# A change to a kernel

A Trainium2 kernel in raw Bass. Each change is traced through the code before it is run; then its result is given, and at the end why.

## The inputs

From the reference program:

~~~python
kernel_name = 'mk_xattn_ffn_d1_seqx_r8_09ea27'
~~~

The reference program's inputs, by name, type and shape:

~~~text
x: float32 [16, 64, 256]
ctx_2048: float32 [16, 64, 256]
L0_xattn_w: float32 [256]
L0_xattn_u: float32 [256]
L0_ffn_gate_w: float32 [256, 32]
L0_ffn_w_gate: float32 [32, 256, 96]
L0_ffn_w_up: float32 [32, 256, 96]
L0_ffn_w_down: float32 [32, 96, 256]
~~~

## The kernel

This version passes the check below. Parts that the changes do not touch are left out, as marked.

~~~python
from contextlib import ExitStack
import concourse.bass as bass
from concourse import mybir
F32 = mybir.dt.float32
F32R = mybir.dt.float32r
BF16 = mybir.dt.bfloat16
ALU = mybir.AluOpType
ACT = mybir.ActivationFunctionType
AX = mybir.AxisListType
P = 128
TOP = 8
EPS = 1e-5
LIMIT = 60.0
class Chain:
    def __init__(self, engine, sem):
        self.engine, self.sem, self.count, self.turn = engine, sem, 0, None
    def add(self, instruction):
        self.count += 1
        instruction.then_inc(self.sem, 1)
        return self.count if self.turn is None else self.turn * self.per_turn + self.count
    def wait(self, value):
        self.engine.wait_ge(self.sem, value)
    def link(self, instruction):
        self.wait(self.add(instruction))
    def enter(self, turn, per_turn):
        self.turn, self.per_turn, self.entered = turn, per_turn, self.count
    def leave(self, turns):
        assert self.count - self.entered == self.per_turn, (self.count - self.entered, self.per_turn)
        self.count += (turns - 1) * self.per_turn
        self.turn = None
class Unit:
    def __init__(self, n, tile, tiles, slot, norms, capped, by_log=False):
        self.n, self.tile, self.tiles, self.slot = n, tile, tiles, slot
        self.first_norm, self.second_norm = norms or (None, None)
        self.capped = capped
        self.by_log = by_log
    def norm_slot(self, norm):
        return 3 if self.slot == 2 and norm is self.second_norm else self.slot
def program(nc, x, ctx_in, decay, bonus, gate_w, w_gate, w_up, w_down, out):
    NB, S, C = x.shape
    E, _, INTER = w_gate.shape
    T = NB * S
    TILES = T // P
    HALF = T // 2
    HT = TILES // 2
    KT = C // P
    BPT = P // S
    NT = 2
    CAP = 2 * (T * TOP // E)
    FT = E * INTER // P
    EG = 4
    GT = EG * INTER // P
    GF = EG * INTER
    QI = P // EG
    GROUPS = E // EG
    assert GT * P == GF and GT * QI == INTER and CAP >= HALF and KT == 2 and GROUPS % 2 == 0
    PART = KT * GF
# ... lines 58 to 64 left out
    with ExitStack() as stack:
        def sb(name, shape, dt=F32):
            return stack.enter_context(nc.sbuf_tensor(name, shape, dt))
        def sem(name):
            return stack.enter_context(nc.semaphore(name))
# ... lines 70 to 73 left out
        earlier = sb("earlier", [P, P], BF16)
# ... lines 75 to 100 left out
        def sets(name, shape, dt=F32):
            return [sb(f"{name}{i}", shape(n), dt) for i, n in enumerate((NT, NT, 1))]
        def norm_sets(name, shape):
            return [sb(f"{name}{i}", shape(n)) for i, n in enumerate((NT, NT, 1, 1))]
        PAIRS = BPT * KT
# ... lines 106 to 122 left out
        wlo = [sb(f"wlo{i}", [P, 3, PART], F32R) for i in range(2)]
        s_sb = sb("s_sb", [P, HALF])
        t1_sb = sb("t1_sb", [P, HALF])
        t_sb = sb("t_sb", [P, HALF])
        t_hi = [sb(f"t_hi{i}", [P, HALF], F32R) for i in range(2)]
        t_lo = [sb(f"t_lo{i}", [P, HALF], F32R) for i in range(2)]
        bank = [stack.enter_context(nc.psum_tensor(f"bank{i}", [P, 512], F32)) for i in range(8)]
        y_ps, w_ps = bank[0:2], bank[4]
        ring = (bank[2], bank[3], bank[6])
        def g_ps(k):
            return ring[2 * k % 3]
        def u_ps(k):
            return ring[(2 * k + 1) % 3]
        first_x1_ps = bank[4][:].rearrange("p (t c) -> p t c", c=C)
        k_ps = [bank[2], bank[5], bank[5]]
        mixed_ps = k_ps
        v_ps = [bank[3], bank[7], bank[5][:, 256:512]]
        h_ps = [bank[0], bank[7], bank[7]]
        logits_ps = [bank[1][:, 0:NT * E], bank[1][:, 0:NT * E], bank[7][:, 256:256 + E]]
        terms_ps = [bank[1][:, 128:128 + NT * 2 * E], bank[1][:, 128:128 + NT * 2 * E], bank[7][:, 448:448 + 2 * E]]
        first_counts_ps = bank[7][:, 0:E]
        ranks_ps = bank[7][:, 288:288 + 2 * E]
        parts_ps = [*(bank[7][:, 256:256 + NT * P // 2].bitcast(BF16) for _ in range(2)),
                    bank[7][:, 384:384 + P // 2].bitcast(BF16)]
        def pairs(ps, n):
            return ps[:, 0:n * PAIRS * S].rearrange("p (b s) -> p b s", s=S)
        den_ps = [pairs(ps, n) for ps, n in zip(k_ps, (NT, NT, 1))]
        num_ps = [pairs(ps, n) for ps, n in zip(v_ps, (NT, NT, 1))]
        wts = [ps.rearrange("p (n e) -> p n e", e=E) for ps in logits_ps]
        rest = [first_rest, first_rest, bank[7][:, 448:448 + E].rearrange("p (n e) -> p n e", e=E)]
        replaced = [ps.rearrange("p (n e) -> p n e", e=E) for ps in
                    (bank[1][:, 64:64 + NT * E], bank[1][:, 64:64 + NT * E], bank[7][:, 480:480 + E])]
        def y_tile(t):
            return y_ps[t // NT][:, t % NT * C:(t % NT + 1) * C]
# ... lines 157 to 177 left out
        w_turned, g_ready, u_ready, down_done = sem("w_turned"), sem("g_ready"), sem("u_ready"), sem("down_done")
        s_ready, t1_ready, t_ready, t_hi_ready, t_lo_ready = sem("s_ready"), sem("t1_ready"), sem("t_ready"), sem("t_hi_ready"), sem("t_lo_ready")
        y_ready, out_ready = sem("y_ready"), sem("out_ready")
        first_units = [Unit(n, NT * n, NT, n, (n, n + 2), False, by_log=True) for n in range(2)]
        first, second = first_units
        first_routed, second_routed = (Unit(n, NT * n, NT, n, None, False) for n in range(2))
        LATER = range(2, 2 + HT)
        def later(n):
            return Unit(n, n + 2, 1, 2, (n * 2, n * 2 + 1), True)
        def cycle(it, k):
            n, at = divmod((it - 1) * TURN_STEPS + k, CYCLE)
            n += LATER[0]
            return at, later(n), later_routed(n), later(n + 1) if n + 1 in LATER else None
        def later_routed(n):
            return Unit(n, n + 2, 1, 2, None, True)
        TURNS = GROUPS // 2
        TURN_STEPS = 2 * GT
        PASSES = (0, 1)
        WHOLE = (None,)
        FIRST_STEPS = GROUPS * GT + TURN_STEPS
        ALL_STEPS = FIRST_STEPS + GROUPS * GT
        FIRST_SPREADS = GROUPS + 2
        CYCLE = 5
        def steps_before(half, it):
            if half:
                return it * TURN_STEPS + FIRST_STEPS
            return it * TURN_STEPS + TURN_STEPS if it else 0
        def spreads_before(half, it):
            if half:
                return it * 2 + FIRST_SPREADS
            return it * 2 + 2 if it else 0
        def steps_of_last_user(half, it, ahead):
            return it * TURN_STEPS + ((FIRST_STEPS if half else TURN_STEPS) + (ahead - 1) * GT)
        def pair_before(half, it):
            return it + half * (TURNS - 1)
        def first_group(half, it):
            return (TURNS - 1 - it) * 2 if half else it * 2
        def columns(p):
            return slice(0, HALF if p is None else NT * P)
        def tokens_of(half, p):
            return slice(half * HALF + (p or 0) * NT * P, half * HALF + (HALF if p is None else (p + 1) * NT * P))
        def raw_parts(slot, part):
            r = raw[slot][:, part, :]
            if part < 2:
                return r.rearrange("p (n j q) -> p j n q", j=GT, q=QI)
            return r
        def split_view(w, slot, part):
            v = w[slot][:, part, :]
            if part < 2:
                return v.rearrange("p (j n q) -> p j n q", j=GT, q=QI)
            return v
        def up_weight(w, slot, part, k, j):
            at = (j * KT + k) * P
            return w[slot][:, part, at:at + P]
        def down_weight(w, slot, j):
            return w[slot][:, 2, j * C:(j + 1) * C]
        block = stack.enter_context(nc.Block())
        @block.sync
        def _(sp):
# ... lines 237 to 239 left out
            sp.dma_start(x_sb[:, HT:, :], xt[:, HT:, :]).then_inc(x_landed[2], 16)
            def load(slot, group):
                experts = bass.ds(group * EG, EG)
                for part, w in ((0, wg_dram), (1, wu_dram)):
                    sp.dma_start(raw[slot][:, part, :].rearrange("p (k e i) -> p k e i", k=KT, e=EG),
                                 w[:, :, experts, :]).then_inc(raw_landed[slot], 16)
                for j in range(GT):
                    sp.dma_start(raw[slot][:, 2, j * C:(j + 1) * C], wd_dram[experts, :, j, :]).then_inc(raw_landed[slot], 16)
# ... lines 248 to 250 left out
            def load_context(n):
                sp.wait_ge(v_turned, n)
                sp.dma_start(ctx_tile[:], ct[:, bass.ds(n + 2, 1), :]).then_inc(tile_landed, 16)
            def reload(half, slot, it):
                done = pair_before(half, it) * 6 + (slot + 1) * 3
                sp.wait_ge(w_hi_ready, done)
                sp.wait_ge(w_lo_ready, done)
                load(slot, first_group(half, it + 1) + slot)
# ... lines 259 to 270 left out
        def _(pool):
# ... lines 272 to 291 left out
            pool.memset(neg_half[:], -0.5).then_inc(consts_ready, 1)
            def split_low(slot, part, group, users_done=None):
                pool.wait_ge(w_hi_ready, group * 3 + part + 1)
                if users_done is not None:
                    pool.wait_ge(down_done, users_done + 2)
                pool.tensor_tensor(split_view(wlo, slot, part), raw_parts(slot, part),
                                   split_view(whi, slot, part).bitcast(F32), ALU.subtract).then_inc(w_lo_ready, 1)
            pool.wait_ge(consts_ready, 2)
            def power(u, norm):
                pool.wait_ge(var_ready, norm + 1)
                row = u.norm_slot(norm)
                chain.link(pool.tensor_tensor(rstd[row][:], var[row][:], neg_half[:, 0:u.tiles], ALU.pow))
                pool.tensor_tensor(offset[row][:], neg_mean[row][:], rstd[row][:], ALU.mult).then_inc(rstd_ready, 1)
            def keep_low(u):
                pool.wait_ge(h_lo_ready, u.n + 1)
                pool.tensor_copy(h_lo[:, :, bass.ds(u.tile * P, P)], tile_lo[:].bitcast(F32)).then_inc(h_lo_kept, 1)
# ... lines 308 to 317 left out
            def product_low(n, k, p):
                pool.wait_ge(t_hi_ready, n + 2)
                pool.wait_ge(down_done, n + 1)
                c = columns(p)
                pool.tensor_tensor(t_lo[k % 2][:, c], t_sb[:, c], t_hi[k % 2][:, c].bitcast(F32), ALU.subtract).then_inc(t_lo_ready, 1)
            def turn(half, it, passes, beside={}, split=(1, 2), leave_last=False, tiles=None):
                for p in passes:
                    for k in range(TURN_STEPS):
                        if tiles:
                            tiles[0](it, k)
                        if not (leave_last and k == TURN_STEPS - 1):
                            product_low(steps_before(half, it) + (p or 0) * TURN_STEPS + k, k, p)
                        for stage in beside.get((p or 0, k), []):
                            stage()
                        if tiles:
                            tiles[1](it, k)
                        ahead = k // GT + 1
                        if ahead in split and p in (None, ahead - 1):
                            split_low(ahead % 2, k % GT, pair_before(half, it) * 2 + ahead, steps_of_last_user(half, it, ahead))
            third = later(2)
            turn(0, 0, PASSES, {(0, 0): [lambda: power(second, second.second_norm)],
                                (0, 2): [lambda: power(third, third.first_norm)]}, split=(2,))
            def tiles_beside(it, k):
                at, back, _, front = cycle(it, k)
                if at == 0:
                    power(back, back.second_norm)
                    if front:
                        power(front, front.first_norm)
            def tiles_before(it, k):
                at, back, _, _ = cycle(it, k)
                if at == 2:
                    keep_low(back)
            for it in range(1, TURNS):
                turn(0, it, WHOLE, tiles=(tiles_before, tiles_beside), split=(1, 2) if it < TURNS - 1 else (1,))
            turn(1, 0, WHOLE, split=(2,))
            with pool.Fori(1, TURNS - 1) as it:
                turn(1, it, WHOLE)
            turn(1, TURNS - 1, WHOLE, split=(1,), leave_last=True)
        @block.scalar
        def _(act):
# ... lines 358 to 365 left out
            def decay_factors(n, table):
                act.wait_ge(small_landed, 32)
                act.wait_ge(zeroed, 1)
                for k in range(KT):
                    rows = table[:, k * n * BPT:(k + 1) * n * BPT, 1:]
                    nc.scalar.activation(rows, rows, ACT.Exp, bias=decay_sb[:, k:k + 1]).then_inc(factors_ready, 1)
            def bonus_gain():
                act.wait_ge(shift_ready, 1)
                nc.scalar.activation(gain[:], near[:], ACT.Exp).then_inc(factors_ready, 1)
            def exps(u):
                act.wait_ge(k_turned if u.slot < 2 else v_turned, u.n + 1)
                per = u.tiles * BPT
                for to in (keys[u.slot], den_ps[u.slot]):
                    for k in range(KT):
                        rows = slice(k * per, (k + 1) * per)
                        last = nc.scalar.activation(to[:, rows, :], den_ps[u.slot][:, rows, :], ACT.Exp, bias=shift[:, k:k + 1])
                    if to is keys[u.slot]:
                        last.then_inc(weights_ready, 1)
                last.then_inc(keys_ready, 1)
            def norm_apply(u, src, ready, norm):
                act.wait_ge(rstd_ready, norm + 1)
                row = u.norm_slot(norm)
                for t in range(u.tiles):
                    tile = u.tile + t
                    last = nc.scalar.activation(normed[row][:, t, :], src[:, bass.ds(tile, 1), :] if u.slot == 2 else src[:, tile, :],
                                                ACT.Identity, bias=offset[row][:, t:t + 1], scale=rstd[row][:, t:t + 1])
                last.then_inc(ready, 1)
            def norm_x(u):
                act.wait_ge(x_landed[u.slot], 32 if u.slot == 0 else 16)
                norm_apply(u, x_sb, k_normed, u.first_norm)
            def norm_h(u):
                norm_apply(u, first_x1_ps if u is first else x1, h_normed, u.second_norm)
            def keep_x1():
                act.wait_ge(var_ready, first.second_norm + 1)
                for t in range(NT):
                    last = nc.scalar.activation(x1[:, t, :].rearrange("p (c k) -> p c k", k=KT),
                                                first_x1_ps[:, t, :].rearrange("p (k c) -> p c k", k=KT), ACT.Copy)
                last.then_inc(x1_kept, 1)
            def begin_invert(u):
                act.wait_ge(den_ready, u.n + 1)
                chain.link(nc.scalar.activation(inv[u.slot][:], den_ps[u.slot], ACT.Ln))
            def end_invert(u):
                nc.scalar.activation(inv[u.slot][:], inv[u.slot][:], ACT.Exp, scale=-1.0).then_inc(inv_ready, 1)
            def spread_experts():
                act.wait_ge(consts_ready, 2)
                nc.scalar.activation(spread[:], expert3[:, :, None].to_broadcast([3 * E, E, QI]), ACT.Copy).then_inc(tables_ready, 1)
# ... lines 412 to 422 left out
            def route_exps(u):
                act.wait_ge(max_ready, u.n + 1)
                for t in range(u.tiles):
                    at = wts[u.slot][:, t, :]
                    last = nc.scalar.activation(at, at, ACT.Exp, bias=neg_max[u.slot][:, t:t + 1])
                last.then_inc(expd_ready, 1)
            def take_route(u):
                act.wait_ge(parts_turned, u.n + 1)
                cols = u.tiles * P
                fr = parts_ps[u.slot][0:3 * E, 0:cols]
                nc.scalar.activation(route[:, bass.ds(u.tile * P, cols)], fr, ACT.Copy).then_inc(route_ready, 1)
            def widen(u):
                act.wait_ge(mask_ready, u.n + 1)
                for t in range(u.tiles):
                    last = nc.scalar.activation(wide[u.slot][1][:, t], chosen[:, u.tile + t, EG:2 * EG, None].to_broadcast([P, EG, QI]), ACT.Copy)
                last.then_inc(widened, 1)
            def fetch_silu(n):
                act.wait_ge(silu_fetched, n + 1)
                nc.scalar.activation(table_out[:], table_in[:], ACT.Silu).then_inc(silu_fetched, 1)
            def split_high(slot, part, group, users_done=None):
                act.wait_ge(raw_landed[slot], group * 40 + (80 - slot * 40))
                if users_done is not None:
                    act.wait_ge(down_done, users_done + 2)
                nc.scalar.activation(split_view(whi, slot, part), raw_parts(slot, part), ACT.Copy).then_inc(w_hi_ready, 1)
# ... lines 447 to 461 left out
            norm_h(first)
            begin_invert(second)
            take_h(first)
            end_invert(second)
            for part in range(2):
                split_high(1, part, 1)
            route_exps(first_routed)
            def step(n, k, p, between=(), tiles=None, after=()):
                c = columns(p)
                act.wait_ge(g_ready, n + 1)
                act.wait_ge(t1_ready, n + 1)
                nc.scalar.activation(s_sb[:, c], g_ps(k)[:, c], ACT.Silu).then_inc(s_ready, 1)
                for stage in between:
                    stage()
                if tiles:
                    tiles()
                act.wait_ge(t_ready, n + 2)
                act.wait_ge(down_done, n + 1)
                nc.scalar.activation(t_hi[k % 2][:, c], t_sb[:, c], ACT.Copy).then_inc(t_hi_ready, 1)
                for stage in after:
                    stage()
            def turn(half, it, passes, beside={}, split=(1, 2), tiles=None, after={}):
                for p in passes:
                    for k in range(TURN_STEPS):
                        step(steps_before(half, it) + (p or 0) * TURN_STEPS + k, k, p, beside.get((p or 0, k), []), tiles and (lambda: tiles[0](it, k)),
                             [lambda: tiles[1](it, k)] if tiles else after.get((p or 0, k), []))
                        ahead = k // GT + 1
                        if ahead in split and p in (None, ahead - 1):
                            split_high(ahead % 2, k % GT, pair_before(half, it) * 2 + ahead, steps_of_last_user(half, it, ahead))
            third = later(2)
# ... lines 492 to 500 left out
            def tiles_beside(it, k):
                at, back, routed, front = cycle(it, k)
                if at == 0 and back.n > LATER[0]:
                    take_route(later_routed(back.n - 1))
                elif at == 1:
                    norm_h(back)
                    if front:
                        norm_x(front)
                elif at == 2:
                    take_h(back)
                    if front:
                        exps(front)
                    route_exps(routed)
            def tiles_after(it, k):
                at, back, _, _ = cycle(it, k)
                if at == 2:
                    fetch_silu(back.n - 1)
# ... lines 518 to 524 left out
        def _(pe):
            def turn_kv(u):
                if u is first:
                    pe.wait_ge(consts_ready, 1)
                pe.wait_ge(k_normed, u.n + 1)
                if u.slot < 2:
                    context = ctx_sb[:, u.tile:u.tile + u.tiles, :]
                else:
                    pe.wait_ge(tile_landed, (u.n - 1) * 16)
                    pe.wait_ge(h_normed, u.n)
                    context = ctx_tile[:]
                for to, src, turned in ((k_ps[u.slot], normed[u.slot][:], k_turned), (v_ps[u.slot], context, v_turned)):
                    if turned is v_turned and u.slot < 2:
                        pe.wait_ge(ctx_landed[u.slot], 16)
                    for t in range(u.tiles):
                        rows = src[:, t, :].rearrange("p (c k) -> p k c", k=KT)
                        for k in range(KT):
                            at = (k * u.tiles + t) * P
                            last = nc.tensor.transpose(to[:, at:at + P], rows[:, k, :], ident[:])
                    last.then_inc(turned, 1)
            def begin_residual():
                pe.wait_ge(x_landed[0], 32)
                nc.tensor.matmul(first_x1_ps.rearrange("p t (k c) -> p t k c", k=KT), ident[:],
                                 x_sb[:, 0:NT, :].rearrange("p t (c k) -> p t k c", k=KT), start=True, stop=False)
            def end_residual():
                pe.wait_ge(consts_ready, 2)
                pe.wait_ge(mixed_ready, 1)
                for t in range(NT):
                    for k in range(KT):
                        last = nc.tensor.matmul(first_x1_ps[:, t, k * P:(k + 1) * P], mixed[0][:, (k * NT + t) * P:(k * NT + t + 1) * P],
                                                neg_ident[:], start=False, stop=(t == NT - 1 and k == KT - 1))
                last.then_inc(mixed_turned, 1)
            def turn_mixed(u):
                pe.wait_ge(mixed_ready, u.n + 1)
                for t in range(u.tiles):
                    for k in range(KT):
                        at = (t * KT + k) * P
                        last = nc.tensor.transpose(mixed_ps[u.slot][:, at:at + P],
                                                   mixed[u.slot][:, (k * u.tiles + t) * P:(k * u.tiles + t + 1) * P], ident[:])
                last.then_inc(mixed_turned, 1)
            def turn_h(u):
                pe.wait_ge(h_normed, u.n + 1)
                if u.slot == 2:
                    pe.wait_ge(route_ready, u.n)
                    if isinstance(u.n, int) and u.n == 2:
                        pe.wait_ge(counted, 1)
                for t in range(u.tiles):
                    rows = normed[u.norm_slot(u.second_norm)][:, t, :]
                    rows = rows.rearrange("p (k c) -> p k c", k=KT) if u is first else rows.rearrange("p (c k) -> p k c", k=KT)
                    for k in range(KT):
                        at = (k * u.tiles + t) * P
                        last = nc.tensor.transpose(h_ps[u.slot][:, at:at + P], rows[:, k, :], ident[:])
                last.then_inc(h_turned, 1)
            def logits(u):
                if u.slot == 1:
                    pe.wait_ge(mask_ready, 1)
                if u is first_routed:
                    pe.wait_ge(gate_ready, 1)
                pe.wait_ge(h_hi_ready, u.n + 1)
                def operands(t):
                    if u.slot == 2:
                        return tile_hi[:], tile_lo[:]
                    cols = slice((u.tile + t) * P, (u.tile + t + 1) * P)
                    return h_hi[:, :, cols], h_lo[:, :, cols]
                to = terms_ps[u.slot].rearrange("p (t a e) -> p t a e", a=2, e=E)
                both = gate_both[:].rearrange("p k a e -> p k (a e)")
                def with_hi(t, k, **flags):
                    return nc.tensor.matmul(terms_ps[u.slot][:, t * 2 * E:(t + 1) * 2 * E], operands(t)[0][:, k, :], both[:, k, :], **flags)
                def with_lo(t, k, **flags):
                    return nc.tensor.matmul(to[:, t, 0], operands(t)[1][:, k, :], gate_hi[:, k, :], **flags)
                if u is first_routed:
                    nc.tensor.matmul(terms_ps[u.slot], zeros_bf[:, 0:P], zeros_bf[:, 0:u.tiles * 2 * E], start=True, stop=False)
                    for t in range(u.tiles):
                        for k in range(KT):
                            with_hi(t, k, start=False, stop=False)
                pe.wait_ge(h_lo_ready, u.n + 1)
                for t in range(u.tiles):
                    if u is not first_routed:
                        for k in range(KT):
                            with_hi(t, k, start=(k == 0), stop=False)
                    for k in range(KT):
                        last = with_lo(t, k, start=False, stop=(k == KT - 1 and (u is not first_routed or t == u.tiles - 1)))
                last.then_inc(logits_ready, 1)
            def first_counts():
                pe.wait_ge(mask_ready, 2)
                pe.wait_ge(consts_ready, 2)
                chosen = [mask[slot][:, t, :] for slot in range(2) for t in range(NT)]
                for n, m in enumerate(chosen):
                    last = nc.tensor.matmul(first_counts_ps, ones_bf[:], m, start=(n == 0), stop=(n == len(chosen) - 1))
                last.then_inc(ranks_ready, 1)
            def ranks(u):
                pe.wait_ge(mask_ready, u.n + 1)
                nc.tensor.matmul(ranks_ps[:, 0:E], earlier[:], mask[u.slot][:, 0, :], start=True, stop=True)
                nc.tensor.matmul(ranks_ps[:, E:2 * E], ones_bf[:], mask[u.slot][:, 0, :], start=True, stop=True).then_inc(ranks_ready, 1)
            def turn_parts(u):
                pe.wait_ge(parts_ready, u.n + 1)
                if u.slot < 2:
                    pe.wait_ge(counted, 1)
                    pe.wait_ge(route_ready, u.n)
                to = parts_ps[u.slot]
                for t in range(u.tiles):
                    last = nc.tensor.transpose(to[0:3 * E, t * P:(t + 1) * P], parts[u.slot][:, t, :], ident_bf[:])
                last.then_inc(parts_turned, 1)
            def project(n, half, p, part, slot, j, group):
                c, tokens = columns(p), tokens_of(half, p)
                ps, ready = ((g_ps(j), g_ready), (u_ps(j), u_ready))[part]
                if part == 0 and (not isinstance(n, int) or n >= 2):
                    pe.wait_ge(t_ready, n)
                elif part == 1 and (not isinstance(n, int) or n >= 1):
                    pe.wait_ge(s_ready, n)
                if j == 0:
                    pe.wait_ge(w_hi_ready, group * 3 + (part + 1))
                    pe.wait_ge(w_lo_ready, group * 3 + (part + 1))
                terms = [(w, h, k) for k in range(KT) for w, h in ((whi, h_hi), (whi, h_lo), (wlo, h_hi))]
                for i, (w, h, k) in enumerate(terms):
                    last = nc.tensor.matmul(ps[:, c], up_weight(w, slot, part, k, j), h[:, k, tokens],
                                            start=(i == 0), stop=(i == len(terms) - 1))
                last.then_inc(ready, 1)
            def weights(n, half, p, slot, group, fresh=False):
                pe.wait_ge(t1_ready, n + 1)
                def turn_wide(t, w):
                    return nc.tensor.transpose(w_ps[:, t * P:(t + 1) * P], w.rearrange("p e i -> p (e i)"), ident[:])
                if p is not None:
                    pe.wait_ge(widened if slot else wide_ready, p + 1)
                    for t in range(NT):
                        last = turn_wide(t, wide[p][slot][:, t])
                    last.then_inc(w_turned, 1)
                    return
                pe.wait_ge(tables_ready, 1)
                pe.wait_ge(route_ready, NT + (HT - fresh if half else 0))
                tiles = HT - fresh
                last = nc.tensor.matmul(w_ps[:, 0:tiles * P], spread[:].rearrange("p e i -> p (e i)")[:, group * P:(group + 1) * P],
                                        route[:, half * HALF:half * HALF + tiles * P], start=True, stop=True)
                if fresh:
                    pe.wait_ge(last_weighed, 1)
                    last = turn_wide(HT - 1, wide[0][0][:, 0])
                last.then_inc(w_turned, 1)
            def down(n, p, slot, j, odd, group, last=False):
                if j == 0:
                    pe.wait_ge(w_hi_ready, group * 3 + 3)
                    pe.wait_ge(w_lo_ready, group * 3 + 3)
                pe.wait_ge(t_hi_ready, n + 2)
                tiles = range(HT) if p is None else range(p * NT, (p + 1) * NT)
                def product(t, a, b, stop=False):
                    at = (t - tiles[0]) * P
                    return nc.tensor.matmul(y_tile(t), a[odd][:, at:at + P], down_weight(b, slot, j), start=False, stop=stop)
# ... lines 671 to 674 left out
                for t in tiles:
                    done = product(t, t_lo, whi, last and t % NT == NT - 1)
                    if last and t == NT - 1:
                        done.then_inc(y_ready, 1)
                done.then_inc(down_done, 1)
            def keep_clock(count):
                for i in range(count):
                    nc.tensor.matmul(bank[6][:], zeros_bf[:, 0:P], zeros_bf[:], start=(i == 0), stop=(i == count - 1))
            def start_sum(m):
                nc.tensor.matmul(y_ps[m][:], zeros_bf[:, 0:P], zeros_bf[:], start=True, stop=False)
            def turn(half, it, passes, beside={}, after={}, tiles=None):
                first_turn = it == 0
                last_turn = half == 1 and it == TURNS - 1
                group = pair_before(half, it) * 2
                for p in passes:
                    for k in range(TURN_STEPS):
                        n = steps_before(half, it) + (p or 0) * TURN_STEPS + k
                        slot, j = k // GT, k % GT
                        started = half == 0 and first_turn and p == 0 and k == 0
                        if not started:
                            project(n, half, p, 1, slot, j, group + slot)
                        if tiles:
                            tiles[0](it, k)
                        if j == 0:
                            weights(n, half, p, slot, first_group(half, it) + slot, fresh=half == 1 and first_turn and k == 0)
                        if started:
                            pass
                        elif k < TURN_STEPS - 1:
                            project(n + 1, half, p, 0, (k + 1) // GT, (k + 1) % GT, group + (k + 1) // GT)
                        elif p == 0:
                            project(n + 1, half, 1, 0, 0, 0, group)
                        elif half == 0 and it == TURNS - 1:
                            pe.wait_ge(h_hi_kept, HT)
                            pe.wait_ge(h_lo_kept, HT)
                            project(n + 1, 1, None, 0, 0, 0, group)
                        elif not last_turn:
                            project(n + 1, half, None, 0, 0, 0, group + 2)
                        for stage in beside.get((p or 0, k), []):
                            stage()
                        if tiles:
                            tiles[1](it, k)
                        if half == 0 and first_turn and k == 0:
                            start_sum(p)
                        if half and first_turn and k == 1:
                            pe.wait_ge(out_ready, 2)
                            for m in range(HT // NT):
                                start_sum(m)
                        if k > 0:
                            down(n - 1, p, (k - 1) // GT, (k - 1) % GT, (k - 1) % 2, group + (k - 1) // GT)
                        elif p == 1:
                            down(n - 1, 0, 1, GT - 1, 1, None)
                        elif half or not first_turn:
                            down(n - 1, 1 if half == 0 and it == 1 else None, 1, GT - 1, 1, None, last=half == 1 and first_turn)
                        for stage in after.get((p or 0, k), []):
                            stage()
                        if tiles:
                            tiles[2](it, k)
            pe.sem_inc(down_done, 2)
            pe.wait_ge(consts_ready, 1)
            keep_clock(10)
            turn_kv(first)
            begin_residual()
            turn_kv(second)
            keep_clock(4)
            pe.wait_ge(inv_ready, 1)
            keep_clock(5)
            pe.wait_ge(keys_ready, 2)
            keep_clock(3)
            end_residual()
            keep_clock(6)
            pe.wait_ge(var_ready, first.second_norm + 1)
            keep_clock(3)
            pe.wait_ge(rstd_ready, first.second_norm + 1)
            keep_clock(3)
            turn_h(first)
            keep_clock(2)
            logits(first_routed)
            project(0, 0, 0, 0, 0, 0, 0)
            project(0, 0, 0, 1, 0, 0, 0)
            project(1, 0, 0, 0, 0, 1, 0)
            third = later(2)
            turn(0, 0, PASSES, {(0, 0): [lambda: turn_mixed(second)],
                                (0, 3): [lambda: logits(second_routed), lambda: turn_kv(third)],
                                (1, 0): [first_counts],
                                (1, 1): [lambda: turn_parts(first_routed)],
                                (1, 3): [lambda: turn_parts(second_routed)],
                                (1, 5): [lambda: turn_mixed(third)]},
                 {(0, 2): [lambda: turn_h(second)]})
            def tiles_within(it, k):
                at, _, routed, _ = cycle(it, k)
                if at == 2:
                    logits(routed)
            def tiles_beside(it, k):
                at, back, routed, front = cycle(it, k)
                if at == 0 and back.n > LATER[0]:
                    turn_parts(later_routed(back.n - 1))
                elif at == 1:
                    turn_h(back)
                elif at == 3 and front:
                    ranks(routed)
            def tiles_after(it, k):
                at, _, routed, front = cycle(it, k)
                if at == 2 and not front:
                    ranks(routed)
                elif at == 1 and front:
                    turn_kv(front)
                elif at == 4:
                    turn_mixed(front)
# ... lines 783 to 790 left out
        def _(dve):
# ... lines 792 to 799 left out
            def settle():
                dve.sem_inc(settled, 1)
            def link_settled(instruction):
                chain.link(instruction)
                settle()
            def norm_stats(src, *units):
# ... lines 806 to 814 left out
                for u, row in zip(units, rows):
                    nc.vector.tensor_scalar(neg_mean[row][:], mv[row][:, :, 0], -1.0, None, ALU.mult)
                    nc.vector.tensor_scalar(var[row][:], mv[row][:, :, 1], EPS, None, ALU.add).then_inc(var_ready, 1)
            def stats_x(u):
                dve.wait_ge(x_landed[u.slot], 32 if u.slot == 0 else 16)
                norm_stats(x_sb, u)
            def bonus_parts():
                dve.wait_ge(small_landed, 32)
                nc.vector.tensor_scalar(near[:], bonus_sb[:], LIMIT, -LIMIT, ALU.min, ALU.max)
                link(nc.vector.tensor_scalar(shrink[:], bonus_sb[:], -1.0, 0.0, ALU.mult, ALU.min))
                nc.vector.tensor_scalar(shift[:], shrink[:], -LIMIT, None, ALU.max).then_inc(shift_ready, 1)
            def flat(a):
                return a.rearrange("p b s -> p (b s)")
            def by_row(a):
                return a[:].rearrange("p (b s) -> p b s", s=S)
            def begin_sums(u):
                s = u.slot
                p = num_ps[s]
                dve.wait_ge(v_turned, u.n + 1)
                if s == 2:
                    dve.wait_ge(keys_ready, u.n + 1)
                link(nc.vector.tensor_scalar(by_row(mixed[s])[:, :, 0:1], p[:, :, 0:1], -1.0 if u.by_log else 1.0, None, ALU.mult))
                dve.wait_ge(weights_ready, u.n + 1)
                return chain.add(nc.vector.tensor_tensor(p, keys[s][:], p, ALU.mult))
            def scan(u, i):
                s = u.slot
                by_decay = factors[0 if s < 2 else 1][:]
                dve.wait_ge(factors_ready, KT if s < 2 else 2 * KT + 1)
                return chain.add(nc.vector.tensor_tensor_scan(flat(state[s][:, i]), flat(by_decay), flat((num_ps, den_ps)[i][s]),
                                                              0.0, ALU.mult, ALU.add))
            def scan_keys(u):
                dve.wait_ge(keys_ready, u.n + 1)
                return scan(u, 1)
            def scan_values(u, weighed):
                chain.wait(weighed)
                return scan(u, 0)
            def sums(u):
                weighed = begin_sums(u)
                q_done = scan_keys(u)
                return q_done, scan_values(u, weighed)
            def fraction(u, i, done):
                sl, per = u.slot, u.tiles * BPT
                now, before = (num_ps, den_ps)[i][sl], state[sl][:, i]
                dve.wait_ge(factors_ready, KT + 1)
                chain.wait(done)
                for k in range(KT):
                    rows = slice(k * per, (k + 1) * per)
                    last = nc.vector.scalar_tensor_tensor(out=now[:, rows, 1:], in0=now[:, rows, 1:], scalar=gain[:, k:k + 1],
                                                          in1=before[:, rows, 0:S - 1], op0=ALU.mult, op1=ALU.add)
                return last
            def denominators(u):
                fraction(u, 1, scan_keys(u)).then_inc(den_ready, 1)
            def numerators(u, weighed):
                chain.add(fraction(u, 0, scan_values(u, weighed)))
            def fractions(u, q_done, p_done):
                chain.add(fraction(u, 0, p_done))
                return chain.add(fraction(u, 1, q_done))
            def invert(u, done):
                chain.wait(done)
                link(nc.vector.reciprocal(inv[u.slot][:], den_ps[u.slot]))
            in_sums = {}
            def all_sums(u):
                in_sums[u.slot] = sums(u)
            def all_fractions(u):
                in_sums[u.slot] = fractions(u, *in_sums[u.slot])
            def end_sums(u):
                invert(u, in_sums[u.slot])
            def fractions_and_inverse(u):
                all_fractions(u)
                end_sums(u)
            def begin_refine(u):
                s = u.slot
                dve.wait_ge(inv_ready, u.n + 1)
                link(nc.vector.tensor_tensor(den_ps[s], den_ps[s], inv[s][:], ALU.mult))
            def end_refine(u):
                s = u.slot
                link(nc.vector.scalar_tensor_tensor(out=inv[s][:], in0=den_ps[s], scalar=2.0, in1=inv[s][:],
                                                    op0=ALU.subtract, op1=ALU.mult))
            def mix(u):
                s = u.slot
                nc.vector.tensor_tensor(by_row(mixed[s])[:, :, 1:], num_ps[s][:, :, 1:], inv[s][:][:, :, 1:],
                                        ALU.mult).then_inc(mixed_ready, 1)
            def add_mixed(*units):
                for u in units:
                    dve.wait_ge(mixed_turned, u.n + 1)
                    for t in range(u.tiles):
                        y = mixed_ps[u.slot][:, t * C:(t + 1) * C].rearrange("p (k c) -> p c k", k=KT)
                        last = nc.vector.tensor_tensor(x1[:, u.tile + t, :].rearrange("p (c k) -> p c k", k=KT),
                                                       x_sb[:, u.tile + t, :].rearrange("p (c k) -> p c k", k=KT), y,
                                                       ALU.subtract if u.by_log else ALU.add)
                link_settled(last)
            def stats_h(u):
                if u is first:
                    dve.wait_ge(mixed_turned, 1)
                norm_stats(first_x1_ps if u is first else x1, u)
            def h_low(u):
                dve.wait_ge(h_hi_ready, u.n + 1)
                cols = slice(u.tile * P, (u.tile + u.tiles) * P) if u.slot < 2 else None
                fr = h_ps[u.slot][:, 0:KT * u.tiles * P].rearrange("p (k t) -> p k t", k=KT)
                hi, lo = (h_hi[:, :, cols], h_lo[:, :, cols]) if u.slot < 2 else (tile_hi[:], tile_lo[:])
                nc.vector.tensor_tensor(lo, fr, hi.bitcast(F32), ALU.subtract).then_inc(h_lo_ready, 1)
            def largest(u):
                dve.wait_ge(logits_ready, u.n + 1)
                n = slice(0, u.tiles)
                terms = terms_ps[u.slot].rearrange("p (t a e) -> p t a e", a=2, e=E)
                link(nc.vector.reduce_sum(wts[u.slot], terms.rearrange("p t a e -> p t e a"), AX.X))
                nc.vector.tensor_reduce(neg_max[u.slot][:, n], wts[u.slot], AX.X, ALU.max, negate=True).then_inc(max_ready, 1)
            def choose(u):
                dve.wait_ge(expd_ready, u.n + 1)
                settle()
# ... lines 925 to 943 left out
            def normalise(u, to):
                for t in range(u.tiles):
                    last = nc.vector.scalar_tensor_tensor(out=to[:, t, :], in0=wts[u.slot][:, t, :],
                                                          scalar=top_sum[u.slot][:, 1, t:t + 1], in1=mask[u.slot][:, t, :],
                                                          op0=ALU.mult, op1=ALU.mult)
                last.then_inc(mask_ready, 1)
                dve.wait_ge(mask_ready, u.n + 1)
            def keep_chosen(u):
                normalise(u, chosen[:, u.tile:u.tile + u.tiles, :])
            def weigh_last(u):
                last_first = first_group(1, 0) * EG
                dve.wait_ge(ranks_ready, u.n)
                link(nc.vector.tensor_tensor(rank[:, 0, :], ranks_ps[:, 0:E], counts[:], ALU.add))
                of_group = [a[:, 0, last_first:last_first + EG, None].to_broadcast([P, EG, QI]) for a in (rank, wts[u.slot])]
                nc.vector.scalar_tensor_tensor(out=wide[0][0][:, 0], in0=of_group[0], scalar=float(CAP), in1=of_group[1],
                                               op0=ALU.is_lt, op1=ALU.mult).then_inc(last_weighed, 1)
            def weigh(u):
                s, n = u.slot, slice(0, u.tiles)
# ... lines 962 to 976 left out
            def count_first(_):
                dve.wait_ge(ranks_ready, 1)
                nc.vector.tensor_copy(counts[:], first_counts_ps).then_inc(counted, 1)
# ... lines 980 to 992 left out
            h_low(first)
            begin_refine(second)
            largest(first_routed)
            end_refine(second)
            choose(first_routed)
            mix(second)
            def step(n, k, p, spreads):
                c = columns(p)
                dve.wait_ge(w_turned, spreads)
                dve.wait_ge(s_ready, n + 1)
                dve.wait_ge(t_ready, n + 1)
                nc.vector.tensor_tensor(t1_sb[:, c], w_ps[:, c], s_sb[:, c], ALU.mult).then_inc(t1_ready, 1)
                dve.wait_ge(t1_ready, n + 2)
                dve.wait_ge(u_ready, n + 1)
                dve.wait_ge(t_hi_ready, n + 1)
                dve.wait_ge(t_lo_ready, n + 1)
                nc.vector.tensor_tensor(t_sb[:, c], u_ps(k)[:, c], t1_sb[:, c], ALU.mult).then_inc(t_ready, 1)
            def turn(half, it, passes, beside={}, tiles=None):
                for p in passes:
                    for k in range(TURN_STEPS):
                        step(steps_before(half, it) + (p or 0) * TURN_STEPS + k, k, p,
                             spreads_before(half, it) + (p or 0) * 2 + k // GT + 1)
                        for stage, u in beside.get((p or 0, k), []):
                            stage(u)
                        if tiles:
                            tiles(it, k)
            def add_output(half, q):
                for t in range(q * NT, (q + 1) * NT):
                    rows = x1[:, half * HT + t, :]
                    last = nc.vector.tensor_tensor(rows, rows, y_tile(t), ALU.add)
                last.then_inc(out_ready, 1)
            def first_output(q):
                if q:
                    dve.wait_ge(down_done, FIRST_STEPS + 2)
                else:
                    dve.wait_ge(y_ready, 1)
                    dve.wait_ge(x1_kept, 1)
                add_output(0, q)
            third = later(2)
            turn(0, 0, PASSES, {(0, 0): [(add_mixed, second), (stats_h, second)],
                                (0, 1): [(keep_chosen, first_routed)],
                                (0, 2): [(stats_x, third), (h_low, second)],
                                (0, 3): [(largest, second_routed)],
                                (0, 4): [(choose, second_routed), (keep_chosen, second_routed)],
                                (0, 5): [(weigh, first_routed)],
                                (1, 0): [(count_first, None), (all_sums, third)],
                                (1, 1): [(weigh, second_routed)],
                                (1, 2): [(all_fractions, third)],
                                (1, 3): [(end_sums, third)],
                                (1, 4): [(mix, third)]})
            def tiles_beside(it, k):
                at, back, routed, front = cycle(it, k)
                if at == 0:
                    add_mixed(back)
                    stats_h(back)
                    if front:
                        stats_x(front)
                elif at == 1:
                    h_low(back)
                elif at == 2:
                    largest(routed)
                    choose(routed)
                    if front:
                        all_sums(front)
                    else:
                        weigh_last(routed)
                elif at == 3:
                    fractions_and_inverse(front)
                elif at == 4:
                    mix(front)
                    weigh(routed)
# ... lines 1064 to 1071 left out
            dve.wait_ge(down_done, ALL_STEPS)
            nc.vector.tensor_tensor(t_lo[1][:], t_sb[:], t_hi[1][:].bitcast(F32), ALU.subtract).then_inc(t_lo_ready, 1)
            dve.wait_ge(y_ready, 2)
            add_output(1, 0)
            dve.wait_ge(down_done, ALL_STEPS + 2)
            add_output(1, 1)
_INS = ['x', 'ctx_2048', 'L0_xattn_w', 'L0_xattn_u', 'L0_ffn_gate_w', 'L0_ffn_w_gate', 'L0_ffn_w_up', 'L0_ffn_w_down']
_OUTS = [((16, 64, 256), 'float32')]
def kernel(**inputs):
# ... lines 1081 to 1086 left out
    for name in _INS:
        a = _np.ascontiguousarray(inputs[name])
        arrays[f"in_{name}_dram"] = a
        args.append(nc.dram_tensor(f"in_{name}_dram", a.shape, _mybir.dt.from_np(a.dtype), kind="ExternalInput").ap())
    for i, (shape, dtype) in enumerate(_OUTS):
        dt = _mybir.dt.from_np(_np.dtype(dtype))
        args.append(nc.dram_tensor(f"out_{i}_dram", shape, dt, kind="ExternalOutput").ap())
# ... lines 1094 to 1098 left out
~~~

## The check

Each version is built for the chip and then run in the instruction-level simulator with its race detector on. The run must end, and the outputs must be finite and agree with the reference within bounds. A version can fail by a data race, a semaphore race, a deadlock, NaN or inf, wrong values, a read of memory that it has not written, or a refusal by the build. The simulator fills memory that was never written with NaN and refuses most reads of bytes that still belong to an earlier tile. The race detector takes semaphore waits and drains, with what follows from them, as order. Queue order serves between TensorE's matmuls and transposes, except in the row-tile case below; on another engine it does not order a compute instruction's write after an earlier compute instruction's read, whatever the distance. It also counts as data races, when nothing orders them, two engines on one PSUM bank and 32-partition quadrant, reads included; two matmuls from different row tiles of one tiling mode into one bank and quadrant; and two Pool instructions in which different Q7 cores both read or both write the same 16 partitions, the cores being counted from each operand's start partition. A wait on an engine's compute instruction covers its earlier compute instructions. Most reads of SBUF or PSUM bytes last written under another tensor's name are refused, padding included.

## Change 1, to the kernel above

~~~diff
--- before.py
+++ after.py
@@ -335,7 +335,7 @@
                         if ahead in split and p in (None, ahead - 1):
                             split_low(ahead % 2, k % GT, pair_before(half, it) * 2 + ahead, steps_of_last_user(half, it, ahead))
             third = later(2)
-            turn(0, 0, PASSES, {(0, 0): [lambda: power(second, second.second_norm)],
+            turn(0, 0, PASSES, {(0, 1): [lambda: power(second, second.second_norm)],
                                 (0, 2): [lambda: power(third, third.first_norm)]}, split=(2,))
             def tiles_beside(it, k):
                 at, back, _, front = cycle(it, k)
@@ -597,6 +597,7 @@
                     for t in range(u.tiles):
                         for k in range(KT):
                             with_hi(t, k, start=False, stop=False)
+                    keep_clock(2)
                 pe.wait_ge(h_lo_ready, u.n + 1)
                 for t in range(u.tiles):
                     if u is not first_routed:
@@ -691,7 +692,7 @@
                         n = steps_before(half, it) + (p or 0) * TURN_STEPS + k
                         slot, j = k // GT, k % GT
                         started = half == 0 and first_turn and p == 0 and k == 0
-                        if not started:
+                        if not (half == 0 and first_turn and p == 0 and k < 2):
                             project(n, half, p, 1, slot, j, group + slot)
                         if tiles:
                             tiles[0](it, k)
@@ -747,19 +748,20 @@
             pe.wait_ge(rstd_ready, first.second_norm + 1)
             keep_clock(3)
             turn_h(first)
-            keep_clock(2)
+            keep_clock(3)
             logits(first_routed)
             project(0, 0, 0, 0, 0, 0, 0)
             project(0, 0, 0, 1, 0, 0, 0)
             project(1, 0, 0, 0, 0, 1, 0)
+            project(1, 0, 0, 1, 0, 1, 0)
             third = later(2)
             turn(0, 0, PASSES, {(0, 0): [lambda: turn_mixed(second)],
-                                (0, 3): [lambda: logits(second_routed), lambda: turn_kv(third)],
+                                (0, 3): [lambda: turn_h(second)],
+                                (0, 4): [lambda: logits(second_routed), lambda: turn_kv(third)],
                                 (1, 0): [first_counts],
                                 (1, 1): [lambda: turn_parts(first_routed)],
                                 (1, 3): [lambda: turn_parts(second_routed)],
-                                (1, 5): [lambda: turn_mixed(third)]},
-                 {(0, 2): [lambda: turn_h(second)]})
+                                (1, 5): [lambda: turn_mixed(third)]})
             def tiles_within(it, k):
                 at, _, routed, _ = cycle(it, k)
                 if at == 2:
@@ -1029,11 +1031,11 @@
                     dve.wait_ge(x1_kept, 1)
                 add_output(0, q)
             third = later(2)
-            turn(0, 0, PASSES, {(0, 0): [(add_mixed, second), (stats_h, second)],
-                                (0, 1): [(keep_chosen, first_routed)],
-                                (0, 2): [(stats_x, third), (h_low, second)],
-                                (0, 3): [(largest, second_routed)],
-                                (0, 4): [(choose, second_routed), (keep_chosen, second_routed)],
+            turn(0, 0, PASSES, {(0, 0): [(add_mixed, second)],
+                                (0, 1): [(stats_h, second), (keep_chosen, first_routed)],
+                                (0, 2): [(stats_x, third)],
+                                (0, 3): [(h_low, second)],
+                                (0, 4): [(largest, second_routed), (choose, second_routed), (keep_chosen, second_routed)],
                                 (0, 5): [(weigh, first_routed)],
                                 (1, 0): [(count_first, None), (all_sums, third)],
                                 (1, 1): [(weigh, second_routed)],
~~~

### Trace

1. The diff, hunk by hunk.
 - Pool: `power(second, second.second_norm)` moves from (0,0) to (0,1). It touches var_ready, rstd_ready, rstd, offset.
 - PE `logits`: `keep_clock(2)` is added for `first_routed` only, writing bank 6.
 - PE `turn`: the u projection is now skipped for k < 2 of the first pass instead of k = 0 only.
 - PE prologue: `keep_clock(2)` becomes 3, and `project(1, 0, 0, 1, 0, 1, 0)` is added. They touch u_ps(1), u_ready, s_ready.
 - PE stages: `turn_h(second)` moves from after (0,2) to beside (0,3); `logits(second_routed)` and `turn_kv(third)` move to (0,4). They touch banks 7, 1 and 5.
 - DVE stages: `stats_h(second)` moves to (0,1), `h_low(second)` to (0,3), `largest(second_routed)` to (0,4).

2. Sizes. `raw_landed` is waited at `group * 40 + (80 - slot * 40)`, so one load gives 80 = 16·(2 + GT) and GT = 3. TURN_STEPS is then 6. INTER is 96 and the bank 1 offsets fit E = 32. Pass 0 is n = 0..5 and pass 1 is n = 6..11. Ring: g0 bank 2, u0 bank 3, g1 bank 6, u1 bank 2, g2 bank 3, u2 bank 6.

3. Added `keep_clock`. Can it destroy live data? It writes all of bank 6 with start on the first matmul. The first ring use of bank 6 is g(1), issued later on PE with `start=(i == 0)`. No k_ps, v_ps, h_ps, logits or parts view lies in bank 6, so no other engine is there yet. The open group on `terms_ps` is in bank 1; the Trainium skill's PSUM page confines the flag clearing to the written bank and quadrants, so bank 1's bits survive. `keep_clock` is defined before the first call of `logits`. Closed.

4. Early u(1). Does it overwrite g(0), also in bank 2? `project` with part 1 and n = 1 executes `pe.wait_ge(s_ready, n)`, value 1. That increment is on the ACT silu of step 0, which reads `g_ps(0)[:, c]`. The write follows the read. Weights: j = 1 skips the weight wait, but `project(0, ..., 1, ...)` just before waited w_hi_ready and w_lo_ready for part 1 of group 0. Closed.

5. Is u(1) issued once? At k = 1 the new condition skips it. At k = 0 g(1) is not repeated because of `started: pass`. At k = 2 u(2) runs normally, waiting s_ready 2. u_ready therefore counts u0, u1, u2 in order, and DVE's `dve.wait_ge(u_ready, n + 1)` still matches. g(3) returns to bank 2 after t_ready 3, which is t(1), the reader of u(1). Closed.

6. Can PE's new wait for s_ready 1, before weights(0) and `turn_mixed(second)`, close a cycle? ACT's printed stages before step 0 need h_normed inputs, den_ready 2, h_turned 1, raw weights and max_ready 1. The last needs logits(first_routed), which PE has issued. Silu(0) needs g_ready 1 and t1_ready 1. The latter must be the initial value, since DVE step 0 waits t1_ready 2 straight after its own increment. None of these needs weights(0) or turn_mixed(second). Closed for the printed lines.

7. `stats_h(second)` on DVE at (0,1). Its input x1 is settled by the chain wait in `add_mixed`. DVE order remains stats_h(second) giving var_ready 4, then stats_x(third) giving 5. Pool order remains norm 3, then norm 4. Pool at k = 1 first does product_low(1), which needs t_hi_ready 3, hence ACT's t_hi(1), and only then does power(second). The norm_stats body is partly left out.

8. Which ACT placement does this demand? `norm_h(second)` waits rstd_ready 4, so it must come after t_hi(1), for instance between silu(2) and t_hi(2). Placed between silu(1) and t_hi(1) it would be a cycle: ACT waits for Pool, which waits for t_hi(1). The ACT table for turn(0, 0) is left out (lines 492 to 500), so this cannot be closed by a line. The old PE table put turn_h(second) after the down of (0,2), which fits norm_h in ACT step 2 and is slightly late for step 1. The later cycle pairs DVE and Pool at 0 with ACT at 1, which would have fitted step 1. The risk stays open.

9. `turn_h(second)` at (0,3) beside. Before it PE does u(3) (s_ready 3), weights(3) (t1_ready 4, widened 1) and g(4) (t_ready 4, so t(2)). t(2) needs only t_hi(1). So take_h(second) in ACT step 2 or step 3 is satisfiable, provided widen(first_routed) precedes it on ACT. widen needs mask_ready 1, which keep_chosen at DVE (0,1) supplies. Its ACT place is also left out.
 Bank 7 was last read by DVE's mix(second), before mixed_ready 2, which turn_mixed(second) waited on PE. Closed for memory.

10. `h_low(second)` after DVE t(3). t(3) needs t_hi(2) and product_low(2), neither of which needs h_low. It waits h_hi_ready 2 from take_h, fed by turn_h before down(2). No cycle with take_h between silu(3) and t_hi(3).

11. `logits(second_routed)` at (0,4). It needs mask_ready 1, h_hi_ready 2 and h_lo_ready 2. PE got there with s_ready 4 and t_ready 5, that is t(3), and h_low follows t(3) on DVE without needing step 4. DVE `largest` follows t(4), which needs t_hi(3) and u(4). An ACT route_exps(second) between silu(4) and t_hi(4) can then be met, and `choose` follows on DVE. Bank 1's earlier wts are read by keep_chosen(first), covered by mask_ready 1. choose is partly left out.

12. Does pass 1 still start late enough? `start_sum(1)` writes bank 1 at k = 0 of pass 1, after weights(6) waited t1_ready 7, t1 of step 5. That DVE instruction comes after the (0,4) stages and its completion covers them, route_exps included through expd_ready. g(6), issued at k = 5, reads tokens 256:512 of h_hi and h_lo; PE waited for both at (0,4). Closed.

13. `turn_kv(third)` writes bank 5. The last reader is add_mixed(second), before stats_x(third) on DVE; k_normed 3 follows from var_ready 5 through Pool and ACT. exps(third), at ACT step 4 or later, can be met, since PE at (0,4) needs only silu(3) and t_hi(2) from ACT. Closed.

14. first_counts writes bank 7 at (1,0) after mask_ready 2, which comes after h_low(second) on DVE and, through h_hi_ready, after take_h. Closed.

15. Weighing. The riskiest new access is u(1) into bank 2, closed by `pe.wait_ge(s_ready, n)`. No race, stale read or illegal operand appears. What remains is a possible deadlock if the unseen ACT table holds norm_h(second) too early or widen(first_routed) too late. The moved PE, DVE and Pool stages agree with norm_h in step 2, take_h in step 3 and route_exps in step 4, which also fits the old table. The forecast is a pass, with deadlock as the alternative.

Verdict before the run: it passes the check (chance of passing: 73 in 100).

### Result

The version passed the check. It also gave the right result on a Trainium2 chip.

## Why change 1 passed

A near version failed with a data race:

~~~text
PsumBankConflict: PSUM bank conflict (core 0): Activation READ(bank2) and the earlier PE WRITE(bank2) both use PSUM bank 2, partitions 0-31, and nothing orders them: the earlier instruction is PE instruction #97 and engine Activation is only synchronized with PE instructions through #79.
Prior Instruction I-1259 :  PE Matmult out=[dt.float32@bank2_set+256:[[512, 128], [1, 256]]] in=[dt.float32r@h_hi_set+1024:[[2048, 128], [1, 256]], dt.float32r@wlo0_set+1152:[[2304, 128], [1, 128]]] start_tensor_calc=False stop_tensor_calc=True tile_size=(128, 128) tile_position=(0, 0)  update:S[u_ready]++1
[cut]
~~~

From that version to this one (the hunks that bear on the fault; 6 others are left out):

~~~diff
--- before.py
+++ after.py
@@ -130,11 +130,8 @@
         y_ps, w_ps = bank[0:2], bank[4]
         ring = (bank[2], bank[3], bank[6])
-        def in_ring(count, n, p):
-            halves = 0 if p is None else (count + 2 * n) // 3 % 2
-            return ring[(count + 2 * n) % 3][:, halves * NT * P:halves * NT * P + (HALF if p is None else NT * P)]
-        def g_ps(n, p):
-            return in_ring(0, n, p)
-        def u_ps(n, p):
-            return in_ring(1, n, p)
+        def g_ps(k):
+            return ring[2 * k % 3]
+        def u_ps(k):
+            return ring[(2 * k + 1) % 3]
         first_x1_ps = bank[4][:].rearrange("p (t c) -> p t c", c=C)
         k_ps = [bank[2], bank[5], bank[5]]
@@ -630,20 +627,10 @@
                     last = nc.tensor.transpose(to[0:3 * E, t * P:(t + 1) * P], parts[u.slot][:, t, :], ident_bf[:])
                 last.then_inc(parts_turned, 1)
-            FIRST_AHEAD = 3
-            def project_first(n, part):
-                p, k = divmod(n, TURN_STEPS)
-                project(n, 0, p, part, k // GT, k % GT, k // GT)
             def project(n, half, p, part, slot, j, group):
-                tokens = tokens_of(half, p)
-                ps, ready = ((g_ps(j, p), g_ready), (u_ps(j, p), u_ready))[part]
-                if p is not None:
-                    if n >= FIRST_AHEAD:
-                        if part == 0:
-                            pe.wait_ge(s_ready, n - 2)
-                        else:
-                            pe.wait_ge(t_ready, n - 1)
-                elif part == 0:
+                c, tokens = columns(p), tokens_of(half, p)
+                ps, ready = ((g_ps(j), g_ready), (u_ps(j), u_ready))[part]
+                if part == 0 and (not isinstance(n, int) or n >= 2):
                     pe.wait_ge(t_ready, n)
-                else:
+                elif part == 1 and (not isinstance(n, int) or n >= 1):
                     pe.wait_ge(s_ready, n)
                 if j == 0:
@@ -764,16 +751,16 @@
             keep_clock(3)
             logits(first_routed)
-            for n in range(2):
-                for part in range(2):
-                    project_first(n, part)
-            project_first(2, 0)
+            project(0, 0, 0, 0, 0, 0, 0)
+            project(0, 0, 0, 1, 0, 0, 0)
+            project(1, 0, 0, 0, 0, 1, 0)
+            project(1, 0, 0, 1, 0, 1, 0)
             third = later(2)
             turn(0, 0, PASSES, {(0, 0): [lambda: turn_mixed(second)],
-                                (0, 3): [lambda: logits(second_routed), lambda: turn_kv(third)],
+                                (0, 3): [lambda: turn_h(second)],
+                                (0, 4): [lambda: logits(second_routed), lambda: turn_kv(third)],
                                 (1, 0): [first_counts],
                                 (1, 1): [lambda: turn_parts(first_routed)],
                                 (1, 3): [lambda: turn_parts(second_routed)],
-                                (1, 5): [lambda: turn_mixed(third)]},
-                 {(0, 2): [lambda: turn_h(second)]})
+                                (1, 5): [lambda: turn_mixed(third)]})
             def tiles_within(it, k):
                 at, _, routed, _ = cycle(it, k)
~~~

The change issues u(1) in the prologue with `project(1, 0, 0, 1, 0, 1, 0)`. Its target is `ring[(2 * k + 1) % 3]` with k = 1, which is bank 2, where g(0) lies until ACT's silu(0) reads it. Inside `project`, `elif part == 1 and (not isinstance(n, int) or n >= 1)` leads to `pe.wait_ge(s_ready, n)` with value 1, and silu(0) makes that increment. The write therefore follows the read.

The near version had no such wait: `if n >= FIRST_AHEAD` skipped both waits under it for n = 1, and the one there for part 1 was on `t_ready`, not `s_ready`. It put u(1) in the other half of the bank: 3 % 3 = 0 and 3 // 3 % 2 = 1, so bank 2, columns 256 to 511. The message shows that write: `bank2_set+256`, `update:S[u_ready]`, and `wlo0_set+1152` = 768 + 384, which is part 1, j = 1, k = 1. With six matmuls per projection, #79 ends g(0) and #97 ends u(1). ACT's wait on g_ready 1 reaches only #79. The read is not printed; it is likely silu(0).

The deciding rule is in the message and the skill's PSUM page: two engines conflict by bank and 32-partition quadrant, even at disjoint columns. The pass and the chip result agree with this order; the near version on a chip is not run.

The trace in hindsight. The forecast was right. Step 4 decided it, naming bank 2, silu(0) and `s_ready` 1.
Step 9, "t(2) needs only t_hi(1)", is false: DVE also waits s_ready 3, u_ready 3 and t_lo_ready 3.
Step 13, "needs only silu(3) and t_hi(2) from ACT", is false: `logits(second_routed)` waits h_hi_ready 2, and `turn_kv(third)` waits k_normed 3 and h_normed 2, all through ACT stages.
Steps 8, 9, 11 and 13 rested on the left-out ACT table for `turn(0, 0, ...)`. The result settles that its placements of `norm_h(second)`, `widen(first_routed)`, `take_h(second)` and `norm_x(third)` form no cycle; where they stand is still not printed.

To carry over. When a projection is issued earlier into a rotating set of PSUM banks, compute its bank and check for a wait on the other engine's last read of that whole bank, since disjoint columns do not separate the two.
